# A change to a kernel

A Trainium2 kernel in raw Bass for eight cores. Each change is traced through the code before it is run; then its result is given, and at the end why.

## The inputs

The reference program's inputs, by name, type and shape, before any split over the cores:

~~~text
dense_ctx: float32 [512, 16]
ids: int32 [512, 39]
tbl_0: float32 [125000, 16]
tbl_1: float32 [1000, 16]
tbl_2: float32 [125000, 16]
tbl_3: float32 [125000, 16]
tbl_4: float32 [125000, 16]
tbl_5: float32 [125000, 16]
tbl_6: float32 [1250, 16]
tbl_7: float32 [1250, 16]
tbl_8: float32 [12500, 16]
tbl_9: float32 [1250, 16]
tbl_10: float32 [1000, 16]
tbl_11: float32 [12500, 16]
tbl_12: float32 [125000, 16]
tbl_13: float32 [125000, 16]
tbl_14: float32 [1000, 16]
tbl_15: float32 [1250, 16]
tbl_16: float32 [12500, 16]
tbl_17: float32 [1000, 16]
tbl_18: float32 [125000, 16]
tbl_19: float32 [12500, 16]
tbl_20: float32 [125000, 16]
tbl_21: float32 [125000, 16]
tbl_22: float32 [125000, 16]
tbl_23: float32 [125000, 16]
tbl_24: float32 [1000, 16]
tbl_25: float32 [125000, 16]
tbl_26: float32 [1000, 16]
tbl_27: float32 [12500, 16]
tbl_28: float32 [125000, 16]
tbl_29: float32 [12500, 16]
tbl_30: float32 [1250, 16]
tbl_31: float32 [1250, 16]
tbl_32: float32 [1000, 16]
tbl_33: float32 [1250, 16]
tbl_34: float32 [1250, 16]
tbl_35: float32 [12500, 16]
tbl_36: float32 [1250, 16]
tbl_37: float32 [12500, 16]
tbl_38: float32 [1250, 16]
W_top1: float32 [400, 512]
b_top1: float32 [512]
W_top2: float32 [512, 256]
b_top2: float32 [256]
W_top3: float32 [256, 1]
L0_rec_W0: float32 [128, 1521]
L0_rec_b0: float32 [128]
L0_rec_W1: float32 [128, 4992]
L0_rec_b1: float32 [128]
L0_rec_W2: float32 [128, 4992]
L0_rec_b2: float32 [128]
~~~

## The kernel

This version passes the check below.

~~~python
from contextlib import ExitStack
import numpy as np
import concourse.bass as bass
from concourse import mybir
ALU = mybir.AluOpType
ACT = mybir.ActivationFunctionType
AX_X = mybir.AxisListType.X
F32 = mybir.dt.float32
F32R = mybir.dt.float32r
I32 = mybir.dt.int32
CORES = 8
P = 128
BANK = 512
BATCH, F, D = 512, 39, 16
H = 128
B = BATCH // CORES
TILE_B = P // D
TILES = B // TILE_B
SINGLES = 2
GATHERS = 3
GATHER_F = F // GATHERS
ROWS = TILE_B * GATHER_F
NGATHER = TILES * GATHERS
SPREAD_GROUPS = [(2, 5), (5, TILES)]
def spread_group_of(t):
    return [a <= t < b for a, b in SPREAD_GROUPS].index(True)
NDELTA = (F + 1) // 2
PAIRS = NDELTA * F
CHUNK_DELTAS = P // F
PAIR_ROWS = CHUNK_DELTAS * F
PAIR_CHUNKS = -(-NDELTA // CHUNK_DELTAS)
PAD_PAIRS = PAIR_CHUNKS * PAIR_ROWS
QUAD_PARTS = [[(0, 2), (2, 4), (4, PAIR_CHUNKS)], [(0, 4), (4, PAIR_CHUNKS)]]
WRAPPED = F + NDELTA - 1
WRAPPED_ROWS = F + PAIR_CHUNKS * CHUNK_DELTAS - 1
WRAPPED_F = WRAPPED_ROWS - F - GATHER_F
JC = BANK // H
CHUNKS = -(-F // JC)
FIELDS = [list(range(c * JC, min(F, c * JC + JC))) for c in range(CHUNKS)]
VBANKS = 5
V_AT, SIDE_AT, QUAD_AT = [2, 3, 0, 1, 6], 4, [7, 5]
LAST_G2_AT, STRIPS = 2, 4
STRIP_B = TILE_B // STRIPS
STRIP = P // STRIPS
ACT_CHUNKS = [[1, 3, 5, 7, 9]] + [[2, 5, 8]] * 2 + [[1, 4, 6, 8]] * 4 + [[0, 2, 4]]
DVE_CHUNKS = [[c for c in range(CHUNKS) if c not in a] for a in ACT_CHUNKS]
NPROD = max(len(a) for a in ACT_CHUNKS)
G2_FIRST = 12
G2_FIELDS = [(0, G2_FIRST), (G2_FIRST, F + 1)]
FE = F + 1
K_TOP = 3
N1, N2 = 512, 256
M1, M2 = N1 // P, N2 // P
WIDE = 96
QUARTER = 32
QUARTERS = P // QUARTER
HALF_B = QUARTER
HALF_T = HALF_B // TILE_B
COL_B0, COL_B2, COL_BT1 = 0, 1, 2
COL_BT2 = COL_BT1 + M1
COL_WT3 = COL_BT2 + M2
NCOLS = COL_WT3 + M2
CONST_IDENT, CONST_TILE = 0, P
CONST_BSEL = CONST_TILE + TILE_B
CONST_JSEL = CONST_BSEL + TILE_B
CONST_FOLD = CONST_JSEL + GATHER_F
NCONST = CONST_FOLD + HALF_B
X0_AT = (PAIR_CHUNKS - QUAD_PARTS[1][0][1]) * P
SIDE_X1, SIDE_G2 = 0, P
SPREAD_EMB_AT = 0
PAIR_PRODUCTS_AT = 3
TURN_AT = 4
TURN_OUT_AT = 5
FORM_AT = {(0, 1): 1, (1, 0): 2, (2, 0): 3, (2, 7): 4, (3, 5): 5, (4, 3): 6, (5, 3): 7}
FIRST_AT = {(1, 1): 2, (2, 1): 3, (2, 8): 4, (3, 6): 5, (4, 4): 6, (5, 4): 7}
PRODUCTS_AT = {(1, 2): 2, (2, 2): 3, (2, 9): 4, (3, 8): 5, (4, 6): 6, (5, 6): 7}
G2_AT = {(2, 1): 0, (3, 1): 1, (4, 1): 2, (4, 9): 3, (5, 9): 4, (6, 9): 5, (7, 7): 6}
Z1_AT = 5
W2_AT = {6: (0, 2), 7: (4, 6, 8)}
LAYER0_FROM = [6, 5, 5] + [2] * (TILES - 3)
LAYER0_PARTS = [range(0, 3), range(3, 5), range(5, 7)]
SPREAD_IN = {3: 0, 6: 1}
Z3_TILE, Z3_AT = 6, 4
W1_AHEAD = [2] * 4 + [4] * (CHUNKS - 4)
LO_FIRST = 4
B1_AT = 4
WARM = [16, 4, 1, 0]
GATHER_STEPS = [9, 13, 17, 21, NGATHER]
def parts_done(t, n):
    return sum(len(QUAD_PARTS[u]) for u in range(t)) + n
def x0_done(t):
    return 2 * min(t, SINGLES) + max(t - SINGLES, 0) + 1
def dve_chunk(t, c):
    return c in DVE_CHUNKS[t]
def sums_done(t, c):
    before = sum(len(FIELDS[x]) for u in range(t) for x in DVE_CHUNKS[u])
    return before + sum(len(FIELDS[x]) for x in DVE_CHUNKS[t] if x <= c)
def muls_done(t, k):
    before = sum(len(FIELDS[x]) for u in range(t) for x in ACT_CHUNKS[u])
    return before + sum(len(FIELDS[x]) for x in ACT_CHUNKS[t][:k + 1])
def partials_done(t, i):
    return sum(len(ACT_CHUNKS[u]) + 1 for u in range(t)) + i
def build_program():
    return bass.Bass("TRN2", target_bir_lowering=False)
def bass_dlrm(nc, table, index, consts, cols, w0, b1, w1, w2, dense, wt1_h, wt1_d, wt2_h, y):
    ctx = ExitStack()
    with ctx:
        def sb(name, shape, dt=F32):
            return ctx.enter_context(nc.sbuf_tensor(name, shape, dt))
        def sem(name):
            return ctx.enter_context(nc.semaphore(name))
        index_raw = sb("index_raw", [ROWS, 2, NGATHER], I32)
        row_of = sb("row_of", [ROWS, NGATHER], I32)
        const_sb = sb("const_sb", [P, NCONST])
        col_sb = sb("col_sb", [P, NCOLS])
        ident = const_sb[:, CONST_IDENT:CONST_IDENT + P]
        tile_mask = const_sb[:, CONST_TILE:CONST_TILE + TILE_B]
        sample_mask = const_sb[0:ROWS, CONST_BSEL:CONST_BSEL + TILE_B]
        parts_fold = const_sb[:, CONST_FOLD:CONST_FOLD + HALF_B]
        field_select = const_sb[0:ROWS, CONST_JSEL:CONST_JSEL + GATHER_F]
        b1_row = sb("b1_row", [P, H])
        emb = sb("emb", [ROWS, NGATHER, D])
        emb_spread = sb("emb_spread", [ROWS, SINGLES, GATHERS, TILE_B, D])
        x0 = sb("x0", [P, TILES, WRAPPED])
        spread = sb("spread", [P, TILES, TILE_B, FE])
        quad_t = sb("quad_t", [P, 2, PAD_PAIRS])
        quad = sb("quad", [PAIR_ROWS, 2, PAIR_CHUNKS * P])
        w0_raw = sb("w0_raw", [PAIR_ROWS, 2, PAIR_CHUNKS * H])
        x0_rows = nc.dram_tensor("x0_rows", (TILES - SINGLES, WRAPPED_ROWS, P), F32, kind="Internal").ap()
        pair_second = w0_raw
        choose = sb("choose", [F, CHUNK_DELTAS, F])
        w0_sum = sb("w0_sum", [PAIR_ROWS, PAIR_CHUNKS * H])
        w_raw = sb("w_raw", [P, F * H])
        w1_hi = sb("w1_hi", [P, F * H], F32R)
        w1_lo = sb("w1_lo", [P, F * H], F32R)
        w2_sb = sb("w2_sb", [P, F * H])
        x1_hi = sb("x1_hi", [P, TILES, P], F32R)
        x1_lo = sb("x1_lo", [P, TILES, P], F32R)
        acc = sb("acc", [P, 2, 2 * H])
        prod = sb("prod", [P, 2, NPROD, JC * H])
        partial = sb("partial", [P, 2, JC * H])
        x2 = sb("x2", [P, 2, H])
        g2_flat = sb("g2_flat", [P, F * B + WIDE])
        g2_sb = g2_flat[:, 0:FE * B].rearrange("p (j b) -> p j b", b=B)
        z2 = g2_flat[:, F * B:F * B + WIDE]
        b0_x16 = sb("b0_x16", [P, 1])
        b2_x16 = sb("b2_x16", [P, 1])
        z1_raw = sb("z1_raw", [P, B])
        z1 = sb("z1", [P, WIDE])
        z3_parts = sb("z3_parts", [P, 2, H])
        z3 = sb("z3", [P, WIDE])
        dense_sb = sb("dense_sb", [D, WIDE])
        wt1 = sb("wt1", [P, K_TOP, N1])
        wt1_dense = sb("wt1_dense", [D, N1])
        wt2 = sb("wt2", [P, M1, N2])
        h1 = sb("h1", [P, M1, WIDE])
        h2 = sb("h2", [P, M2, WIDE])
        y_row = sb("y_row", [1, B])
        ps = ctx.enter_context(nc.psum_tensor("ps", [P, 8, BANK], F32))
        side = ps[:, SIDE_AT, :]
        quad_ps = [ps[:, at, :] for at in QUAD_AT]
        def v(g):
            return ps[:, V_AT[g % VBANKS], :]
        x0_ps = quad_ps[1][:, X0_AT:X0_AT + F]
        def quad_part_ps(t, a, b):
            half = QUAD_PARTS[1][0][1]
            if t == 0 and a < QUAD_PARTS[0][0][1]:
                return v(1)[0:PAIR_ROWS, a * P:b * P]
            if a < half:
                return quad_ps[0][0:PAIR_ROWS, a * P:b * P]
            return quad_ps[1][0:PAIR_ROWS, (a - half) * P:(b - half) * P]
        idle_ps = v(0)[:, 0:P]
        pair_first = quad_ps[1][0:PAIR_ROWS, 0:P]
        x1_ps = [side[:, SIDE_X1:SIDE_X1 + P] if t < SINGLES else quad_ps[0][:, 0:P] for t in range(TILES)]
        g2_ps = side[:, SIDE_G2:SIDE_G2 + TILE_B * FE]
        g2_last_ps = ps[:, LAST_G2_AT:LAST_G2_AT + STRIPS, 0:STRIP_B * FE]
        h1_ps = [(quad_ps[0] if c < M1 // 2 else v(2))[:, (c % 2) * WIDE:(c % 2 + 1) * WIDE] for c in range(M1)]
        z3_parts_ps = [quad_ps[1][:, 0:H], v(3)[:, 0:H]]
        z3_ps = [quad_ps[1][:, H:H + HALF_B], v(3)[:, H:H + HALF_B]]
        h2_ps = [v(4)[:, 0:WIDE], side[:, 0:WIDE]]
        y_ps = quad_ps[1][0:1, 0:WIDE]
        s_index, s_const, s_cols, s_b1, s_w0 = (sem(n) for n in ("s_index", "s_const", "s_cols", "s_b1", "s_w0"))
        s_w1 = [sem(f"s_w1_{c}") for c in range(CHUNKS)]
        s_w2 = sem("s_w2")
        s_top, s_out = sem("s_top"), sem("s_out")
        s_field = [[sem(f"s_field{t}_{n}") for n in range(GATHERS)] for t in range(SINGLES)]
        s_gathered = [sem(f"s_gathered{t}") for t in range(SINGLES, TILES)]
        s_x0_rows = [sem(f"s_x0_rows{t}") for t in range(SINGLES, TILES)]
        s_pairs = [sem(f"s_pairs{t}") for t in range(SINGLES, TILES)]
        s_row_of = sem("s_row_of")
        s_ready = sem("s_ready")
        s_zeros = sem("s_zeros")
        s_w0_sum = sem("s_w0_sum")
        s_w1_hi, s_w1_lo = sem("s_w1_hi"), sem("s_w1_lo")
        s_scaled = sem("s_scaled")
        s_emb_spread = sem("s_emb_spread")
        s_x0_ps = sem("s_x0_ps")
        s_x0 = sem("s_x0")
        s_spread = sem("s_spread")
        s_spread_group = sem("s_spread_group")
        s_quad_t = sem("s_quad_t")
        s_quad_ps = sem("s_quad_ps")
        s_quad = sem("s_quad")
        s_quad_rows = sem("s_quad_rows")
        s_first = sem("s_first")
        s_choose = sem("s_choose")
        s_x1_ps = sem("s_x1_ps")
        s_x1_hi, s_x1_lo = sem("s_x1_hi"), sem("s_x1_lo")
        s_z1 = sem("s_z1")
        s_v = sem("s_v")
        s_sum = sem("s_sum")
        s_mul = sem("s_mul")
        s_partial = sem("s_partial")
        s_x2 = sem("s_x2")
        s_g2_ps = sem("s_g2_ps")
        s_g2 = sem("s_g2")
        s_g2_last = sem("s_g2_last")
        s_z1_full = sem("s_z1_full")
        s_z3_parts_ps, s_z3_parts = sem("s_z3_parts_ps"), sem("s_z3_parts")
        s_z3_ps, s_z3 = sem("s_z3_ps"), sem("s_z3")
        s_h1_ps, s_h2_ps, s_y_ps = sem("s_h1_ps"), sem("s_h2_ps"), sem("s_y_ps")
        s_h1_act, s_h1_dve, s_h2_act, s_h2_dve = (sem(n) for n in ("s_h1_act", "s_h1_dve", "s_h2_act", "s_h2_dve"))
        s_y = sem("s_y")
        def chunk_cols(c):
            return slice(FIELDS[c][0] * H, (FIELDS[c][-1] + 1) * H)
        block = ctx.enter_context(nc.Block())
        @block.sync
        def _(sp):
            sp.dma_start(index_raw[:, :, :], index).then_inc(s_index, 16)
            sp.dma_start(const_sb[:, :], consts).then_inc(s_const, 16)
            sp.dma_start(w0_raw[:, :, :], w0).then_inc(s_w0, 16)
            sp.dma_start(col_sb[:, :], cols).then_inc(s_cols, 16)
            for c in range(CHUNKS):
                if c >= W1_AHEAD[c]:
                    sp.wait_ge(s_w1[c - W1_AHEAD[c]], 16)
                if c == B1_AT:
                    sp.dma_start(b1_row[:, :], b1.broadcast_to([P, H])).then_inc(s_b1, 16)
                sp.dma_start(w_raw[:, chunk_cols(c)], w1[:, chunk_cols(c)]).then_inc(s_w1[c], 16)
            def lay_w2(c):
                a, b = FIELDS[c][0] * H, (FIELDS[c + 1][-1] + 1) * H
                sp.dma_start(w2_sb[:, a:b], w2[:, a:b]).then_inc(s_w2, 16)
            def lay_rows(t):
                g = t * GATHERS
                sp.wait_ge(s_gathered[t - SINGLES], 16 * GATHERS)
                sp.dma_start(x0_rows[t - SINGLES, 0:F, :].rearrange("(g f) (b d) -> (f b) g d", g=GATHERS, d=D),
                             emb[:, g:g + GATHERS, :]).then_inc(s_x0_rows[t - SINGLES], 16)
                for at, one, n in ((F, g, GATHER_F), (F + GATHER_F, g + 1, WRAPPED_F)):
                    sp.dma_start(x0_rows[t - SINGLES, at:at + n, :].rearrange("f (b d) -> (f b) d", d=D),
                                 emb[0:n * TILE_B, one, :]).then_inc(s_x0_rows[t - SINGLES], 16)
            def lay_pairs(t):
                rows = x0_rows[t - SINGLES, :, :]
                sp.wait_ge(s_x0_rows[t - SINGLES], 48)
                if t - 2 >= SINGLES:
                    sp.wait_ge(s_quad_rows, t - 1 - SINGLES)
                else:
                    sp.wait_ge(s_w0_sum, 1)
                for e in range(CHUNK_DELTAS):
                    second = bass.AP(tensor=rows.tensor, offset=rows.offset + e * P,
                                     ap=[[P, F], [CHUNK_DELTAS * P, PAIR_CHUNKS], [1, P]])
                    sp.dma_start(pair_second[e * F:(e + 1) * F, t % 2, :].rearrange("j (c p) -> j c p", p=P),
                                 second).then_inc(s_pairs[t - SINGLES], 16)
            for t in range(SINGLES, TILES):
                lay_rows(t)
                lay_pairs(t)
                for c in W2_AT.get(t, ()):
                    lay_w2(c)
            sp.wait_ge(s_zeros, 1)
            sp.dma_start(dense_sb[:, 0:B], dense).then_inc(s_top, 16)
            sp.dma_start(wt1_dense[:, :], wt1_d).then_inc(s_top, 16)
            sp.dma_start(wt1[:, :, :], wt1_h).then_inc(s_top, 16)
            sp.dma_start(wt2[:, :, :], wt2_h).then_inc(s_top, 16)
            sp.wait_ge(s_y, 1)
            sp.dma_start(y, y_row[:, :]).then_inc(s_out, 16)
            sp.wait_ge(s_out, 16)
        @block.gpsimd
        def _(pool):
            def gather(g):
                t, n = divmod(g, GATHERS)
                nc.gpsimd.indirect_dma_start(
                    emb[:, g, :], None, table, bass.IndirectOffsetOnAxis(row_of[:, g:g + 1], 0)).then_inc(
                        s_field[t][n] if t < SINGLES else s_gathered[t - SINGLES], 16)
            def spread_x0(t):
                pool.wait_ge(s_x0, x0_done(t))
                pool.wait_ge(s_ready, 1)
                nc.gpsimd.tensor_tensor(
                    spread[:, t, :, 0:F], tile_mask.unsqueeze(2).broadcast_to([P, TILE_B, F]),
                    x0[:, t, 0:F].unsqueeze(1).broadcast_to([P, TILE_B, F]), ALU.mult).then_inc(s_spread, 1)
            def sum_products(t, gathers):
                into, last = partial[:, t % 2, :], len(ACT_CHUNKS[t]) - 1
                gathers = list(gathers)
                for k in range(1, last + 1):
                    w = len(FIELDS[ACT_CHUNKS[t][k]]) * H
                    if k > 1:
                        pool.wait_ge(s_partial, partials_done(t, k - 1))
                    elif t >= 2:
                        pool.wait_ge(s_x2, t - 1)
                    pool.wait_ge(s_mul, muls_done(t, k))
                    nc.gpsimd.tensor_tensor(into[:, 0:w], prod[:, t % 2, 0, 0:w] if k == 1 else into[:, 0:w],
                                            prod[:, t % 2, k, 0:w], ALU.add).then_inc(s_partial, 1)
                    if gathers:
                        gather(gathers.pop(0))
                pool.wait_ge(s_partial, partials_done(t, last))
                nc.gpsimd.tensor_tensor(into[:, 0:2 * H], into[:, 0:2 * H], into[:, 2 * H:4 * H],
                                        ALU.add).then_inc(s_partial, 1)
                for g in gathers:
                    gather(g)
            def finish_x2(t):
                into = partial[:, t % 2, :]
                pool.wait_ge(s_partial, partials_done(t, len(ACT_CHUNKS[t])))
                if t < TILES - 1:
                    pool.wait_ge(s_sum, sums_done(t, CHUNKS))
                    nc.gpsimd.tensor_tensor(into[:, 0:2 * H], into[:, 0:2 * H], acc[:, t % 2, :],
                                            ALU.add).then_inc(s_partial, 1)
                    pool.wait_ge(s_partial, partials_done(t + 1, 0))
                if t >= 2:
                    pool.wait_ge(s_g2_ps, t - 1)
                nc.gpsimd.tensor_tensor(x2[:, t % 2, :], into[:, 0:H], into[:, H:2 * H], ALU.add).then_inc(s_x2, 1)
            for one in (z1, z2, z3, dense_sb):
                nc.gpsimd.memset(one[:, B:WIDE], 0.0)
            for several in (h1, h2):
                ins = nc.gpsimd.memset(several[:, :, B:WIDE], 0.0)
            ins.then_inc(s_zeros, 1)
            pool.wait_ge(s_index, 16)
            nc.gpsimd.tensor_tensor(row_of[:, :], index_raw[:, 0, :], index_raw[:, 1, :], ALU.add).then_inc(s_row_of, 1)
            pool.wait_ge(s_row_of, 1)
            for g in range(GATHER_STEPS[0]):
                if g == SINGLES * GATHERS:
                    pool.wait_ge(s_x1_ps, 1)
                gather(g)
            pool.wait_ge(s_const, 16)
            for t in range(TILES):
                if t < SINGLES:
                    spread_x0(t)
                sum_products(t, range(GATHER_STEPS[t], GATHER_STEPS[t + 1]) if t < len(GATHER_STEPS) - 1 else ())
                finish_x2(t)
        @block.scalar
        def _(act):
            def w1_high(c):
                act.wait_ge(s_w1[c], 16)
                nc.scalar.activation(w1_hi[:, chunk_cols(c)], w_raw[:, chunk_cols(c)], ACT.Copy).then_inc(s_w1_hi, 1)
            def copy_x0(t):
                act.wait_ge(s_x0_ps, t + 1)
                nc.scalar.activation(x0[:, t, 0:F], x0_ps, ACT.Copy).then_inc(s_x0, 1)
                if t < SINGLES:
                    nc.scalar.activation(x0[:, t, F:WRAPPED], x0_ps[:, 0:WRAPPED - F], ACT.Copy).then_inc(s_x0, 1)
            def spread_part(group, n):
                a, b = SPREAD_GROUPS[group]
                if n == 0:
                    act.wait_ge(s_ready, 1)
                    act.wait_ge(s_x0, x0_done(b - 1))
                nc.scalar.activation(spread[:, a:b, n, 0:F], x0[:, a:b, 0:F], ACT.Copy,
                                     scale=tile_mask[:, n:n + 1]).then_inc(s_spread_group, 1)
            def copy_quad(t):
                for part, (a, b) in enumerate(QUAD_PARTS[t]):
                    act.wait_ge(s_quad_ps, parts_done(t, part + 1))
                    nc.scalar.activation(quad[:, t % 2, a * P:b * P], quad_part_ps(t, a, b), ACT.Copy).then_inc(s_quad, 1)
            def x1_high(t):
                if t == 0:
                    act.wait_ge(s_cols, 16)
                act.wait_ge(s_x1_ps, t + 1)
                nc.scalar.activation(x1_hi[:, t, :], x1_ps[t], ACT.Identity,
                                     bias=col_sb[:, COL_B0:COL_B0 + 1]).then_inc(s_x1_hi, 1)
            def products(t, c):
                k = ACT_CHUNKS[t].index(c)
                act.wait_ge(s_v, t * CHUNKS + c + 1)
                if t >= 2 and k == 0:
                    act.wait_ge(s_x2, t - 1)
                for x, j in enumerate(FIELDS[c]):
                    nc.scalar.activation(prod[:, t % 2, k, x * H:(x + 1) * H],
                                         v(t * CHUNKS + c)[:, x * H:(x + 1) * H],
                                         ACT.Copy, scale=x0[:, t, j:j + 1]).then_inc(s_mul, 1)
            def g2_out(t):
                act.wait_ge(s_g2_ps, t + 1)
                nc.scalar.activation(g2_sb[:, :, t * TILE_B:(t + 1) * TILE_B],
                                     g2_ps.rearrange("p (b j) -> p j b", b=TILE_B), ACT.Copy).then_inc(s_g2, 1)
            def z3_out(half):
                act.wait_ge(s_z3_parts_ps, half + 1)
                nc.scalar.activation(z3_parts[:, half, :], z3_parts_ps[half], ACT.Copy).then_inc(s_z3_parts, 1)
            def z3_full(half):
                act.wait_ge(s_z3_ps, half + 1)
                nc.scalar.activation(z3[:, half * HALF_B:(half + 1) * HALF_B], z3_ps[half], ACT.Identity,
                                     bias=b2_x16[:, 0:1]).then_inc(s_z3, 1)
            act.wait_ge(s_const, 16)
            nc.scalar.activation(choose[:, :, :], ident[0:F, 0:F].unsqueeze(1).broadcast_to([F, CHUNK_DELTAS, F]),
                                 ACT.Copy).then_inc(s_choose, 1)
            for c in range(2):
                w1_high(c)
            copy_x0(0)
            w1_high(2)
            copy_quad(0)
            w1_high(3)
            x1_high(0)
            nc.scalar.mul(b0_x16[:, :], col_sb[:, COL_B0:COL_B0 + 1], float(D)).then_inc(s_scaled, 1)
            nc.scalar.mul(b2_x16[:, :], col_sb[:, COL_B2:COL_B2 + 1], float(D)).then_inc(s_scaled, 1)
            for t in range(TILES):
                for c in range(CHUNKS):
                    if t == 0 and c + LO_FIRST < CHUNKS:
                        w1_high(c + LO_FIRST)
                    if c == TURN_OUT_AT and t + 1 < SINGLES:
                        copy_quad(t + 1)
                    if t in SPREAD_IN and c < TILE_B:
                        spread_part(SPREAD_IN[t], c)
                    if (t, c - 1) in FORM_AT:
                        copy_x0(FORM_AT[t, c - 1])
                    if c == LAYER0_FROM[t] + len(LAYER0_PARTS) and t + 1 < TILES:
                        x1_high(t + 1)
                    if not dve_chunk(t, c):
                        products(t, c)
                    if (t, c) in G2_AT:
                        g2_out(G2_AT[t, c])
                    if (t, c) == (Z3_TILE, 7):
                        z3_out(0)
                    if (t, c) == (Z3_TILE, 9):
                        z3_full(0)
                    if (t, c) == (TILES - 1, Z1_AT):
                        act.wait_ge(s_z1, TILES)
                        act.wait_ge(s_scaled, 2)
                        nc.scalar.activation(z1[:, 0:B], z1_raw[:, :], ACT.Identity,
                                             bias=b0_x16[:, 0:1]).then_inc(s_z1_full, 1)
            z3_out(1)
            z3_full(1)
            act.wait_ge(s_h1_ps, 1)
            for c in range(M1 // 2):
                nc.scalar.activation(h1[:, c, 0:B], h1_ps[c][:, 0:B], ACT.Relu,
                                     bias=col_sb[:, COL_BT1 + c:COL_BT1 + c + 1]).then_inc(s_h1_act, 1)
            act.wait_ge(s_h2_ps, 1)
            nc.scalar.activation(h2[:, 0, 0:B], h2_ps[0][:, 0:B], ACT.Relu, bias=col_sb[:, COL_BT2:COL_BT2 + 1]).then_inc(s_h2_act, 1)
            act.wait_ge(s_y_ps, 1)
            nc.scalar.activation(y_row[:, :], y_ps[:, 0:B], ACT.Copy).then_inc(s_y, 1)
        @block.vector
        def _(dve):
            def w1_low(c):
                dve.wait_ge(s_w1_hi, c + 1)
                nc.vector.tensor_tensor(w1_lo[:, chunk_cols(c)], w_raw[:, chunk_cols(c)], w1_hi[:, chunk_cols(c)].bitcast(F32),
                                        ALU.subtract).then_inc(s_w1_lo, 1)
            def spread_emb(t):
                if t == 0:
                    dve.wait_ge(s_const, 16)
                for n in range(GATHERS):
                    dve.wait_ge(s_field[t][n], 16)
                    nc.vector.tensor_tensor(
                        emb_spread[:, t, n, :, :],
                        emb[0:ROWS, t * GATHERS + n, :].unsqueeze(1).broadcast_to([ROWS, TILE_B, D]),
                        sample_mask.unsqueeze(2).broadcast_to([ROWS, TILE_B, D]), ALU.mult).then_inc(s_emb_spread, 1)
            def pair_products(t):
                dve.wait_ge(s_x0, x0_done(t) + 1)
                one = x0[:, t, 0:F]
                for part in QUAD_PARTS[t]:
                    a, b = part[0] * CHUNK_DELTAS, min(part[1] * CHUNK_DELTAS, NDELTA)
                    shifted = bass.AP(tensor=one.tensor, offset=one.offset + a, ap=[one.ap[0], [1, b - a], [1, F]])
                    nc.vector.tensor_tensor(
                        quad_t[:, t % 2, a * F:b * F].rearrange("p (e j) -> p e j", j=F),
                        one.unsqueeze(1).broadcast_to([P, b - a, F]), shifted, ALU.mult).then_inc(s_quad_t, 1)
            def row_products(t):
                dve.wait_ge(s_pairs[t - SINGLES], 16 * CHUNK_DELTAS)
                dve.wait_ge(s_first, t - SINGLES + 1)
                dve.wait_ge(s_x1_ps, t - 1)
                nc.vector.tensor_tensor(
                    quad[:, t % 2, :].rearrange("q (c p) -> q c p", p=P),
                    pair_second[:, t % 2, :].rearrange("q (c p) -> q c p", p=P),
                    pair_first.unsqueeze(1).broadcast_to([PAIR_ROWS, PAIR_CHUNKS, P]),
                    ALU.mult).then_inc(s_quad_rows, 1)
            def x1_low(t):
                dve.wait_ge(s_x1_hi, t + 1)
                nc.vector.scalar_tensor_tensor(out=x1_lo[:, t, :], in0=x1_ps[t], scalar=col_sb[:, COL_B0:COL_B0 + 1],
                                               in1=x1_hi[:, t, :].bitcast(F32), op0=ALU.add,
                                               op1=ALU.subtract).then_inc(s_x1_lo, 1)
                nc.vector.tensor_reduce(z1_raw[:, t * TILE_B:(t + 1) * TILE_B],
                                        x1_ps[t].rearrange("p (b d) -> p b d", d=D), AX_X, ALU.add).then_inc(s_z1, 1)
            def sums(t, c):
                done = sums_done(t, c) - len(FIELDS[c])
                k = done - sums_done(t, -1)
                dve.wait_ge(s_v, t * CHUNKS + c + 1)
                if t == 0 and k == 0:
                    dve.wait_ge(s_b1, 16)
                if k == 0 and t >= 2:
                    dve.wait_ge(s_x2, t - 1)
                for x, j in enumerate(FIELDS[c]):
                    into = acc[:, t % 2, (k % 2) * H:(k % 2) * H + H]
                    term = v(t * CHUNKS + c)[:, x * H:(x + 1) * H]
                    weight = x0[:, t, j:j + 1]
                    if k >= 2:
                        dve.wait_ge(s_sum, done - 1)
                    if k == 1:
                        nc.vector.tensor_scalar(into, term, weight, None, ALU.mult).then_inc(s_sum, 1)
                    else:
                        nc.vector.scalar_tensor_tensor(out=into, in0=term, scalar=weight,
                                                       in1=b1_row[:, :] if k == 0 else into,
                                                       op0=ALU.mult, op1=ALU.add).then_inc(s_sum, 1)
                    k += 1
                    done += 1
            for slot in range(2):
                nc.vector.memset(quad_t[:, slot, PAIRS:PAD_PAIRS], 0.0)
            dve.wait_ge(s_const, 16)
            nc.vector.tensor_copy(spread[:, :, :, F], tile_mask.unsqueeze(1).broadcast_to([P, TILES, TILE_B])).then_inc(s_ready, 1)
            dve.wait_ge(s_w0, 16)
            nc.vector.tensor_tensor(w0_sum[:, :], w0_raw[:, 0, :], w0_raw[:, 1, :], ALU.add).then_inc(s_w0_sum, 1)
            w1_low(0)
            spread_emb(0)
            w1_low(1)
            pair_products(0)
            w1_low(2)
            w1_low(3)
            x1_low(0)
            for t in range(TILES):
                for c in range(CHUNKS):
                    if t == 0 and c + LO_FIRST < CHUNKS:
                        w1_low(c + LO_FIRST)
                    if c == SPREAD_EMB_AT and t + 1 < SINGLES:
                        spread_emb(t + 1)
                    if c == PAIR_PRODUCTS_AT and t + 1 < SINGLES:
                        pair_products(t + 1)
                    if dve_chunk(t, c):
                        sums(t, c)
                    if c == LAYER0_FROM[t] + len(LAYER0_PARTS) and t + 1 < TILES:
                        x1_low(t + 1)
                    if (t, c) in PRODUCTS_AT:
                        row_products(PRODUCTS_AT[t, c])
            t = TILES - 1
            dve.wait_ge(s_g2_ps, TILES)
            for n, (a, b) in enumerate(G2_FIELDS):
                nc.vector.tensor_copy(
                    g2_sb[:, a:b, t * TILE_B:(t + 1) * TILE_B].rearrange("p j (s b) -> p s j b", b=STRIP_B),
                    g2_last_ps.rearrange("p s (b j) -> p s j b", b=STRIP_B)[:, :, a:b, :]).then_inc(s_g2_last, 1)
            dve.wait_ge(s_h1_ps, 2)
            for c in range(M1 // 2, M1):
                nc.vector.tensor_scalar(h1[:, c, 0:B], h1_ps[c][:, 0:B], col_sb[:, COL_BT1 + c:COL_BT1 + c + 1], 0.0,
                                        ALU.add, ALU.max).then_inc(s_h1_dve, 1)
            dve.wait_ge(s_h2_ps, 2)
            nc.vector.tensor_scalar(h2[:, 1, 0:B], h2_ps[1][:, 0:B], col_sb[:, COL_BT2 + 1:COL_BT2 + 2], 0.0,
                                    ALU.add, ALU.max).then_inc(s_h2_dve, 1)
        @block.tensor
        def _(pe):
            def form_x0(t):
                if t >= SINGLES:
                    pe.wait_ge(s_quad, parts_done(SINGLES, 0))
                    pe.wait_ge(s_x0, x0_done(t) - 1)
                    if t > SINGLES:
                        pe.wait_ge(s_quad_rows, t - SINGLES)
                elif t > 0:
                    pe.wait_ge(s_quad, parts_done(t, 0))
                if t < SINGLES:
                    for n in range(GATHERS):
                        pe.wait_ge(s_emb_spread, t * GATHERS + n + 1)
                        ins = nc.tensor.matmul(x0_ps[:, n * GATHER_F:(n + 1) * GATHER_F],
                                               emb_spread[:, t, n, :, :].rearrange("r b d -> r (b d)"), field_select,
                                               start=True, stop=True)
                else:
                    pe.wait_ge(s_pairs[t - SINGLES], 16 * CHUNK_DELTAS)
                    ins = nc.tensor.transpose(x0_ps, pair_second[0:F, t % 2, 0:P], ident[0:F, 0:F])
                ins.then_inc(s_x0_ps, 1)
            def form_first(t):
                pe.wait_ge(s_choose, 1)
                pe.wait_ge(s_x0, x0_done(t))
                if t > SINGLES:
                    pe.wait_ge(s_quad_rows, t - SINGLES)
                nc.tensor.matmul(pair_first, choose[:, :, :].rearrange("r e j -> r (e j)"),
                                 pair_second[0:F, t % 2, 0:P], start=True, stop=True).then_inc(s_first, 1)
            def turn_pairs(t):
                if t > 0:
                    pe.wait_ge(s_quad, parts_done(t, 0))
                    pe.wait_ge(s_x0, x0_done(t) + 1)
                for part, (a, b) in enumerate(QUAD_PARTS[t]):
                    pe.wait_ge(s_quad_t, parts_done(t, part + 1))
                    for c in range(a, b):
                        ins = nc.tensor.transpose(quad_part_ps(t, c, c + 1),
                                                  quad_t[:, t % 2, c * PAIR_ROWS:(c + 1) * PAIR_ROWS], ident)
                    ins.then_inc(s_quad_ps, 1)
            def layer0(t, chunks):
                if t == 0:
                    pe.wait_ge(s_w0_sum, 1)
                elif chunks[0] == 0:
                    if t == SINGLES:
                        pe.wait_ge(s_quad, parts_done(SINGLES, 0))
                    else:
                        pe.wait_ge(s_z1, t)
                for c in chunks:
                    if t < SINGLES:
                        pe.wait_ge(s_quad, parts_done(t, [c < b for a, b in QUAD_PARTS[t]].index(True) + 1))
                    else:
                        pe.wait_ge(s_quad_rows, t - SINGLES + 1)
                    ins = nc.tensor.matmul(x1_ps[t], w0_sum[:, c * H:(c + 1) * H], quad[:, t % 2, c * P:(c + 1) * P],
                                           start=(c == 0), stop=(c == PAIR_CHUNKS - 1))
                if chunks[-1] == PAIR_CHUNKS - 1:
                    ins.then_inc(s_x1_ps, 1)
            def layer1(t, c):
                g = t * CHUNKS + c
                if c == 0:
                    pe.wait_ge(s_x1_hi, t + 1)
                if t == 0:
                    pe.wait_ge(s_w1_lo, c + 1)
                if g >= VBANKS:
                    u, e = divmod(g - VBANKS, CHUNKS)
                    if dve_chunk(u, e):
                        pe.wait_ge(s_sum, sums_done(u, e))
                    else:
                        pe.wait_ge(s_mul, muls_done(u, ACT_CHUNKS[u].index(e)))
                out = v(g)[:, 0:len(FIELDS[c]) * H]
                nc.tensor.matmul(out, x1_hi[:, t, :], w1_hi[:, chunk_cols(c)], start=True, stop=False)
                nc.tensor.matmul(out, x1_hi[:, t, :], w1_lo[:, chunk_cols(c)], start=False, stop=False)
                if c == 0:
                    pe.wait_ge(s_x1_lo, t + 1)
                nc.tensor.matmul(out, x1_lo[:, t, :], w1_hi[:, chunk_cols(c)], start=False, stop=True).then_inc(s_v, 1)
            def form_g2(t):
                if t < SINGLES:
                    pe.wait_ge(s_spread, t + 1)
                else:
                    pe.wait_ge(s_spread_group, TILE_B * (spread_group_of(t) + 1))
                if t == 0:
                    pe.wait_ge(s_z1, SINGLES)
                else:
                    pe.wait_ge(s_g2, t)
                pe.wait_ge(s_x2, t + 1)
                nc.tensor.matmul(g2_ps, x2[:, t % 2, :], spread[:, t, :, :].rearrange("p b j -> p (b j)"),
                                 start=True, stop=True).then_inc(s_g2_ps, 1)
            def last_g2(term, first=False, last=False):
                t = TILES - 1
                for n in range(STRIPS):
                    rows = slice(n * STRIP, (n + 1) * STRIP)
                    ins = nc.tensor.matmul(
                        g2_last_ps[:, n, :], term[rows, :],
                        spread[rows, t, n * STRIP_B:(n + 1) * STRIP_B, :].rearrange("p b j -> p (b j)"),
                        start=first, stop=last)
                return ins
            def z3_terms(half, fields):
                for j in fields:
                    q = j % QUARTERS
                    ins = nc.tensor.matmul(z3_parts_ps[half][q * QUARTER:(q + 1) * QUARTER, :],
                                           g2_sb[:, j, half * HALF_B:(half + 1) * HALF_B], w2_sb[:, j * H:(j + 1) * H],
                                           start=(j < QUARTERS), stop=(j >= F - QUARTERS))
                if fields[-1] == F - 1:
                    ins.then_inc(s_z3_parts_ps, 1)
            def fold_z3(half):
                pe.wait_ge(s_z3_parts, half + 1)
                nc.tensor.matmul(z3_ps[half], z3_parts[:, half, :], parts_fold, start=True, stop=True).then_inc(s_z3_ps, 1)
            def keep_warm(n):
                for _ in range(n):
                    nc.tensor.matmul(idle_ps, ident, ident, start=True, stop=True)
            pe.wait_ge(s_const, 16)
            keep_warm(WARM[0])
            form_x0(0)
            keep_warm(WARM[1])
            turn_pairs(0)
            keep_warm(WARM[2])
            layer0(0, range(PAIR_CHUNKS))
            keep_warm(WARM[3])
            for t in range(TILES):
                for c in range(CHUNKS):
                    layer1(t, c)
                    if c == TURN_AT and t + 1 < SINGLES:
                        turn_pairs(t + 1)
                    if 0 <= c - LAYER0_FROM[t] < len(LAYER0_PARTS) and t + 1 < TILES:
                        layer0(t + 1, LAYER0_PARTS[c - LAYER0_FROM[t]])
                    if (t, c) in FORM_AT:
                        form_x0(FORM_AT[t, c])
                    if (t, c) in FIRST_AT:
                        form_first(FIRST_AT[t, c])
                    if (t, c) == (Z3_TILE, Z3_AT):
                        pe.wait_ge(s_w2, 16 * (CHUNKS // 2))
                        pe.wait_ge(s_g2, HALF_T)
                        pe.wait_ge(s_quad_rows, TILES - SINGLES)
                        z3_terms(0, range(F))
                    if (t, c) == (Z3_TILE, 8):
                        fold_z3(0)
                    if (t, c) in G2_AT:
                        form_g2(G2_AT[t, c])
            def add_z2(chunks):
                for c in chunks:
                    nc.tensor.matmul(h1_ps[c], wt1[:, 1, c * P:(c + 1) * P], z2[:, :], start=False, stop=False,
                                     skip_group_check=True)
            pe.wait_ge(s_zeros, 1)
            pe.wait_ge(s_z1_full, 1)
            pe.wait_ge(s_top, 64)
            pe.wait_ge(s_z3, 1)
            def add_dense(chunks):
                for c in chunks:
                    nc.tensor.matmul(h1_ps[c], wt1_dense[:, c * P:(c + 1) * P], dense_sb[:, :], start=False, stop=False,
                                     skip_group_check=True)
            def add_z1(chunks):
                for c in chunks:
                    nc.tensor.matmul(h1_ps[c], wt1[:, 0, c * P:(c + 1) * P], z1[:, :], start=(c % 2 == 0), stop=False,
                                     skip_group_check=True)
            add_z1(range(M1 // 2))
            add_dense(range(M1 // 2))
            pe.wait_ge(s_sum, sums_done(TILES - 1, 7))
            add_z1(range(M1 // 2, M1))
            t, added = TILES - 1, sums_done(TILES - 1, CHUNKS)
            last_half = (added - sums_done(t, -1) - 1) % 2
            pe.wait_ge(s_spread_group, TILE_B * len(SPREAD_GROUPS))
            pe.wait_ge(s_g2, TILES - 1)
            pe.wait_ge(s_mul, muls_done(t, len(ACT_CHUNKS[t]) - 1))
            pe.wait_ge(s_sum, added - 1)
            last_g2(acc[:, t % 2, (1 - last_half) * H:(2 - last_half) * H], first=True)
            pe.wait_ge(s_x2, TILES)
            last_g2(x2[:, t % 2, :])
            pe.wait_ge(s_sum, added)
            last_g2(acc[:, t % 2, last_half * H:(last_half + 1) * H], last=True).then_inc(s_g2_ps, 1)
            add_dense(range(M1 // 2, M1))
            pe.wait_ge(s_g2, TILES - 1)
            for n, (a, b) in enumerate(G2_FIELDS):
                pe.wait_ge(s_g2_last, n + 1)
                z3_terms(1, range(a, min(b, F)))
            add_z2(range(M1 // 2))
            fold_z3(1)
            add_z2(range(M1 // 2, M1))
            pe.wait_ge(s_z3, 2)
            for c in range(M1):
                ins = nc.tensor.matmul(h1_ps[c], wt1[:, 2, c * P:(c + 1) * P], z3[:, :], start=False, stop=True,
                                       skip_group_check=True)
                if c % 2 == 1:
                    ins.then_inc(s_h1_ps, 1)
            for c in range(M2):
                for k in range(M1):
                    if c == 0 and k < M1 // 2:
                        pe.wait_ge(s_h1_act, k + 1)
                    elif c == 0:
                        pe.wait_ge(s_h1_dve, k - M1 // 2 + 1)
                    ins = nc.tensor.matmul(h2_ps[c], wt2[:, k, c * P:(c + 1) * P], h1[:, k, :], start=(k == 0),
                                           stop=(k == M1 - 1))
                ins.then_inc(s_h2_ps, 1)
            for k in range(M2):
                pe.wait_ge(s_h2_dve if k else s_h2_act, 1)
                ins = nc.tensor.matmul(y_ps, col_sb[:, COL_WT3 + k:COL_WT3 + k + 1], h2[:, k, :], start=(k == 0),
                                       stop=(k == M2 - 1))
            ins.then_inc(s_y_ps, 1)
def constants():
    out = np.zeros((P, NCONST), np.float32)
    out[:, CONST_IDENT:CONST_IDENT + P] = np.eye(P, dtype=np.float32)
    for p in range(P):
        out[p, CONST_TILE + p // D] = 1.0
        out[p, CONST_FOLD + p % HALF_B] = 1.0
    for r in range(ROWS):
        out[r, CONST_BSEL + r % TILE_B] = 1.0
        out[r, CONST_JSEL + r // TILE_B] = 1.0
    return out
def gather_layout(fields):
    parts = fields.reshape(TILES, TILE_B, GATHERS, GATHER_F)
    return np.ascontiguousarray(parts.transpose(3, 1, 0, 2).reshape(ROWS, NGATHER))
def pair_layout(w):
    rows = np.zeros((PAD_PAIRS, H), np.float32)
    for q in range(PAIRS):
        delta, j = divmod(q, F)
        rows[q] = w[:, j, (j + delta) % F]
    return rows.reshape(PAIR_CHUNKS, PAIR_ROWS, H).transpose(1, 0, 2).reshape(PAIR_ROWS, PAIR_CHUNKS * H)
def columns(a):
    return np.asarray(a).reshape(-1, P).T
def kernel(**inputs):
    from concourse.bass_utils import run_bass_kernel_spmd as run
    nc = build_program()
    maps = [{} for _ in range(CORES)]
    def given(name, each):
        each = [np.ascontiguousarray(a) for a in each]
        for c in range(CORES):
            maps[c][f"in_{name}_dram"] = each[c % len(each)]
        return nc.dram_tensor(f"in_{name}_dram", each[0].shape, mybir.dt.from_np(each[0].dtype), kind="ExternalInput").ap()
    tables = [np.asarray(inputs[f"tbl_{j}"]) for j in range(F)]
    starts = np.cumsum([0] + [len(a) for a in tables[:-1]]).astype(np.int32)
    ids = np.asarray(inputs["ids"]).reshape(CORES, B, F)
    first_rows = gather_layout(np.broadcast_to(starts, (B, F)))
    index = [np.stack([gather_layout(ids[c]), first_rows], axis=1) for c in range(CORES)]
    w0 = np.asarray(inputs["L0_rec_W0"]).reshape(H, F, F)
    w0_turned = pair_layout(w0.transpose(0, 2, 1))
    w0_turned = w0_turned.copy()
    for q in range(F):
        w0_turned[q % PAIR_ROWS, (q // PAIR_ROWS) * H:(q // PAIR_ROWS + 1) * H] = 0.0
    w0_both = np.stack([pair_layout(w0), w0_turned], axis=1)
    w1 = np.asarray(inputs["L0_rec_W1"]).reshape(H, F, H).transpose(2, 1, 0).reshape(H, F * H)
    w2 = np.asarray(inputs["L0_rec_W2"]).reshape(H, F, H).transpose(2, 1, 0).reshape(H, F * H)
    cols = np.concatenate([columns(inputs[k]) for k in ("L0_rec_b0", "L0_rec_b2", "b_top1", "b_top2", "W_top3")], axis=1)
    dense = np.asarray(inputs["dense_ctx"]).reshape(CORES, B, D).transpose(0, 2, 1)
    wt1 = np.asarray(inputs["W_top1"])
    wt2 = np.asarray(inputs["W_top2"])
    y = nc.dram_tensor("out_y_dram", (1, B), F32, kind="ExternalOutput").ap()
    bass_dlrm(
        nc, given("table", [np.concatenate(tables, axis=0)]), given("index", index), given("consts", [constants()]),
        given("cols", [cols]), given("w0", [w0_both]), given("b1", [np.asarray(inputs["L0_rec_b1"]).reshape(1, H)]),
        given("w1", [w1]), given("w2", [w2]), given("dense", list(dense)),
        given("wt1", [wt1[:K_TOP * P].reshape(K_TOP, P, N1).transpose(1, 0, 2)]), given("wt1_dense", [wt1[K_TOP * P:]]),
        given("wt2", [wt2.reshape(M1, P, N2).transpose(1, 0, 2)]), y)
    r = run(nc, maps, core_ids=list(range(CORES)))
    return np.concatenate([r.results[c]["out_y_dram"] for c in range(CORES)], axis=0).reshape(BATCH, 1)
~~~

## The check

Each version is built for the chip and then run in the instruction-level simulator with its race detector on. The run must end, and the outputs must be finite and agree with the reference within bounds. A version can fail by a data race, a semaphore race, a deadlock, NaN or inf, wrong values, a read of memory that it has not written, or a refusal by the build. The simulator fills memory that was never written with NaN and refuses most reads of bytes that still belong to an earlier tile.

## Change 1, to the kernel above

~~~diff
--- before.py
+++ after.py
@@ -85,6 +85,7 @@
 LO_FIRST = 4
 B1_AT = 4
 WARM = [16, 4, 1, 0]
+IN_FLIGHT = 2
 GATHER_STEPS = [9, 13, 17, 21, NGATHER]
 def parts_done(t, n):
     return sum(len(QUAD_PARTS[u]) for u in range(t)) + n
@@ -183,8 +184,7 @@
         s_w1 = [sem(f"s_w1_{c}") for c in range(CHUNKS)]
         s_w2 = sem("s_w2")
         s_top, s_out = sem("s_top"), sem("s_out")
-        s_field = [[sem(f"s_field{t}_{n}") for n in range(GATHERS)] for t in range(SINGLES)]
-        s_gathered = [sem(f"s_gathered{t}") for t in range(SINGLES, TILES)]
+        s_field = [[sem(f"s_field{t}_{n}") for n in range(GATHERS)] for t in range(TILES)]
         s_x0_rows = [sem(f"s_x0_rows{t}") for t in range(SINGLES, TILES)]
         s_pairs = [sem(f"s_pairs{t}") for t in range(SINGLES, TILES)]
         s_row_of = sem("s_row_of")
@@ -241,7 +241,8 @@
                 sp.dma_start(w2_sb[:, a:b], w2[:, a:b]).then_inc(s_w2, 16)
             def lay_rows(t):
                 g = t * GATHERS
-                sp.wait_ge(s_gathered[t - SINGLES], 16 * GATHERS)
+                for n in range(GATHERS):
+                    sp.wait_ge(s_field[t][n], 16)
                 sp.dma_start(x0_rows[t - SINGLES, 0:F, :].rearrange("(g f) (b d) -> (f b) g d", g=GATHERS, d=D),
                              emb[:, g:g + GATHERS, :]).then_inc(s_x0_rows[t - SINGLES], 16)
                 for at, one, n in ((F, g, GATHER_F), (F + GATHER_F, g + 1, WRAPPED_F)):
@@ -276,9 +277,11 @@
         def _(pool):
             def gather(g):
                 t, n = divmod(g, GATHERS)
+                if g >= IN_FLIGHT:
+                    before, m = divmod(g - IN_FLIGHT, GATHERS)
+                    pool.wait_ge(s_field[before][m], 16)
                 nc.gpsimd.indirect_dma_start(
-                    emb[:, g, :], None, table, bass.IndirectOffsetOnAxis(row_of[:, g:g + 1], 0)).then_inc(
-                        s_field[t][n] if t < SINGLES else s_gathered[t - SINGLES], 16)
+                    emb[:, g, :], None, table, bass.IndirectOffsetOnAxis(row_of[:, g:g + 1], 0)).then_inc(s_field[t][n], 16)
             def spread_x0(t):
                 pool.wait_ge(s_x0, x0_done(t))
                 pool.wait_ge(s_ready, 1)
~~~

### Trace

1. The hunks, in order.
 - The constants gain `IN_FLIGHT = 2`.
 - The semaphore list drops `s_gathered` (one per tile for tiles 2..7). `s_field` grows from tiles 0..1 to `range(TILES)`, with three per tile.
 - `lay_rows` on the sync queue replaces one wait at 48 with three waits at 16 on `s_field[t][0..2]`, ahead of the DMAs that read `emb[:, g:g + GATHERS, :]`.
 - `gather` on the Pool queue gains `pool.wait_ge(s_field[before][m], 16)` for g >= 2, and the indirect DMA now always increments `s_field[t][n]`.
 - No SBUF buffer, PSUM bank or shape changes.

2. Are all names still bound? `s_gathered` was used at its definition, in `lay_rows` and in `gather`, and all three are rewritten. `s_field` is also read in `spread_emb(t)` as `dve.wait_ge(s_field[t][n], 16)`, called for t = 0 and 1 only; those entries keep their meaning. In `gather`, `t, n = divmod(g, GATHERS)` still feeds the increment, and `before, m` are fresh locals that shadow nothing used there.

3. Do the semaphores still fit?
 - B = 64, TILE_B = 8, so TILES = 8; CHUNKS = 10.
 - The five load semaphores, ten `s_w1`, `s_w2`, `s_top` and `s_out` make 18.
 - `s_field` is now 24; `s_x0_rows` and `s_pairs` are 6 each, giving 54.
 - The single ones from `s_row_of` to `s_y` are 43.
 - The total is 97, against 85 before (18 + 6 + 6 + 6 + 6 + 43). The Trainium skill's main page gives 256 hardware semaphores per core, so twelve more leave a wide margin even if some are reserved.

4. Are the indices of the new wait in range? NGATHER = 24.
 - g = 0 and 1: no wait.
 - g = 2: divmod(0, 3) = (0, 0), waits for gather 0.
 - g = 3: (0, 1), gather 1.
 - g = 12: divmod(10, 3) = (3, 1), gather 10.
 - g = 23: divmod(21, 3) = (7, 0), gather 21.
 Every index lies inside an 8 by 3 list. The increment for g = 23 goes to `s_field[7][2]`.

5. Is each awaited gather issued earlier on the same queue? The opening loop issues `range(GATHER_STEPS[0])`, that is 0..8. Then `sum_products` gets 9..12 for t = 0, 13..16 for t = 1, 17..20 for t = 2 and 21..23 for t = 3; for t >= 4 the range is empty, since `len(GATHER_STEPS) - 1` is 4.
 Within a call they go out in order through `gathers.pop(0)`, and the remainder follows in `for g in gathers`. For t = 0, ACT_CHUNKS has five entries, so k runs 1..4 and issues 9, 10, 11, 12. For t = 1, k runs 1..2 and issues 13 and 14, and the tail issues 15 and 16. For t = 3, k runs 1..3 and issues 21, 22, 23. The sequence is monotone, so gather g - 2 always precedes the wait in program order.

6. Can the stall of Pool close a cycle?
 - A gather, once issued, depends on `row_of`, `table` and its own `emb` column, and on no engine's later semaphore. Its completion does not need a later Pool instruction.
 - At g == 6 the code waits `s_x1_ps` at 1 before calling `gather(6)`. Reaching `s_x1_ps` = 1 requires `form_x0(0)`, hence `s_emb_spread` 1..3, hence gathers 0..2. These are out already, along with 3..5, which themselves needed only gathers 1..3 complete. Then `gather(6)` waits for gather 4, already issued.
 - At g = 9, Pool sits after the first add of tile 0 and waits for gather 7, which was issued in the opening loop.
 - Could SP be waiting on Pool while Pool waits on SP? SP's `lay_rows(2)` needs gathers 6..8, all in the opening loop; `lay_rows(3)` needs 9..11, issued in tile 0's products. The new Pool waits name only gather semaphores, never SP's. So the new edges run only from earlier gathers to later Pool instructions, and no cycle appears.

7. Does SP still see all rows landed before it reads `emb`? For t = 2, g = 6: three waits at 16 on `s_field[2][0..2]`, then the first DMA reads columns 6, 7, 8. The later two DMAs read columns 6 and 7 (`one` = g and g + 1), covered by the same waits. For t = 7, g = 21 and columns 21..23 wait on `s_field[7][0..2]`. The DMA page of the Trainium skill says that only the full 16 means all data has landed, and each wait asks for exactly 16 from one DMA.

8. Can different increments meet one wait? Each pair (t, n) comes from exactly one g, and every g is issued once, so each `s_field` semaphore is raised once, to 16. DVE, SP and Pool wait on it without clearing it. An early share of another gather cannot fill the count, the hazard the DMA page describes for two DMAs in flight on one semaphore. The old form waited for the whole 48 from three DMAs; the new form has no sharing at all.

9. Is any ordering lost? The removed wait at 48 is equivalent to the three new waits. Consecutive gathers write different columns `emb[:, g, :]`, never reused, so no write-after-read arises. `row_of` is written once, and `pool.wait_ge(s_row_of, 1)` still precedes every gather. The added Pool waits only delay Pool and thus add order. The neighbouring `tensor_tensor` adds keep their own waits on `s_partial`, `s_mul` and `s_x2`.

10. Are values affected? Addresses, operands and arithmetic are identical; a gather only starts later. Tile t's spread, products and x2 still wait on the same counts, which do not depend on gather timing.

11. Weighing. No fault was met. The riskiest new access is SP's read of `emb[:, g:g + GATHERS, :]` under the renamed semaphores; it is closed by `sp.wait_ge(s_field[t][n], 16)` for all three n. The riskiest new wait is Pool's on gather g - 2, closed by the monotone issue order of step 5. The forecast is that the version passes, with a somewhat later gather stream.

Verdict before the run: it passes the check (chance of passing: 96 in 100).

### Result

The version passed the check.

## Why change 1 passed

A near version failed with a semaphore race:

~~~text
SemaphoreRace: Pool (I-170) waits for semaphore $124 s_gathered2 >= 16, which can be met by Pool (I-166) (incremented it to 16) and also by Pool (I-169) (incremented it to 32): on hardware the wait may pass after either.
~~~

From that version to this one:

~~~diff
--- before.py
+++ after.py
@@ -185,6 +185,5 @@
         s_w2 = sem("s_w2")
         s_top, s_out = sem("s_top"), sem("s_out")
-        s_field = [[sem(f"s_field{t}_{n}") for n in range(GATHERS)] for t in range(SINGLES)]
-        s_gathered = [sem(f"s_gathered{t}") for t in range(SINGLES, TILES)]
+        s_field = [[sem(f"s_field{t}_{n}") for n in range(GATHERS)] for t in range(TILES)]
         s_x0_rows = [sem(f"s_x0_rows{t}") for t in range(SINGLES, TILES)]
         s_pairs = [sem(f"s_pairs{t}") for t in range(SINGLES, TILES)]
@@ -243,5 +242,6 @@
             def lay_rows(t):
                 g = t * GATHERS
-                sp.wait_ge(s_gathered[t - SINGLES], 16 * GATHERS)
+                for n in range(GATHERS):
+                    sp.wait_ge(s_field[t][n], 16)
                 sp.dma_start(x0_rows[t - SINGLES, 0:F, :].rearrange("(g f) (b d) -> (f b) g d", g=GATHERS, d=D),
                              emb[:, g:g + GATHERS, :]).then_inc(s_x0_rows[t - SINGLES], 16)
@@ -279,12 +279,8 @@
                 t, n = divmod(g, GATHERS)
                 if g >= IN_FLIGHT:
-                    u, m = divmod(g - IN_FLIGHT, GATHERS)
-                    if u < SINGLES:
-                        pool.wait_ge(s_field[u][m], 16)
-                    else:
-                        pool.wait_ge(s_gathered[u - SINGLES], 16 * (m + 1))
+                    before, m = divmod(g - IN_FLIGHT, GATHERS)
+                    pool.wait_ge(s_field[before][m], 16)
                 nc.gpsimd.indirect_dma_start(
-                    emb[:, g, :], None, table, bass.IndirectOffsetOnAxis(row_of[:, g:g + 1], 0)).then_inc(
-                        s_field[t][n] if t < SINGLES else s_gathered[t - SINGLES], 16)
+                    emb[:, g, :], None, table, bass.IndirectOffsetOnAxis(row_of[:, g:g + 1], 0)).then_inc(s_field[t][n], 16)
             def spread_x0(t):
                 pool.wait_ge(s_x0, x0_done(t))
~~~

The new Pool wait could most easily have broken over which increment satisfies it. With `IN_FLIGHT = 2`, two gathers may be in flight, and both can belong to one tile. In this version each gather raises its own semaphore: `.then_inc(s_field[t][n], 16)`, with `s_field` built over `range(TILES)`. So `pool.wait_ge(s_field[before][m], 16)` can be met only by gather g - 2, and each semaphore gets one increment of 16.

The near version kept one `s_gathered` per tile and waited `16 * (m + 1)`. For g = 8, `divmod(6, 3)` is (2, 0), and tile 2's three gathers are 6, 7 and 8. The wait is therefore for 16, meant for gather 6, while gather 7, already issued, raises the same semaphore. The message shows this: `s_gathered2 >= 16` can be met by I-166 (to 16) and also by I-169 (to 32); they are likely gathers 6 and 7, and I-170 the wait before gather 8.

The deciding rule is in the message, and the DMA page of the Trainium skill gives the same hazard: with two DMAs in flight on one semaphore, the later one's early engine completions can fill the count. The old wait at `16 * GATHERS` was safe on the shared semaphore because it needed all three gathers in full.

The trace in hindsight. The forecast was right. Step 8 decided it: one gather per semaphore, raised once to 16, so no other gather can fill the count. Steps 4 and 5 support it: the indices stay in range, and gather g - 2 is always issued first. Step 3's 97 semaphores recount correctly (18 + 24 + 6 + 6 + 43), as do the earlier 85.

Step 6 holds too: the waits before gathers 3, 4 and 5 name gathers 1, 2 and 3. It leaves unsaid that gather 2 waits for gather 0, which closes no cycle.

The pass settles the deadlock doubt of step 6 in the simulator; chip behaviour is not run.

To carry over. When a wait on part of a stream of in-flight DMAs is added, check that the awaited DMA has its own semaphore, or that every DMA sharing it is counted by the wait, or is ordered after the wait or after the increments that the wait counts.
